# A change to a kernel

A Trainium2 kernel in raw Bass. Each change is traced through the code before it is run; then its result is given, and at the end why.

## The inputs

The reference program's inputs, by name, type and shape:

~~~text
x: float32 [8, 512, 512]
ctx_768: float32 [8, 77, 384]
L0_xattn_Wq: float32 [512, 512]
L0_xattn_Wk: float32 [384, 512]
L0_xattn_Wv: float32 [384, 512]
L0_xattn_Wo: float32 [512, 512]
L0_xattn_bo: float32 [512]
L0_ffn_clip_x: float32 [1]
L0_ffn_clip_down: float32 [1]
L0_ffn_w_gate: float32 [1408, 512]
L0_ffn_w_up: float32 [1408, 512]
L0_ffn_w_down: float32 [512, 1408]
~~~

## The kernel

This version passes the check below. Parts that the changes do not touch are left out, as marked.

~~~python
import concourse.bass as bass
from concourse import mybir
from contextlib import ExitStack
class Chain:
    def __init__(self, nc, ctx):
        self.nc, self.ctx = nc, ctx
        self.sems, self.count = {}, {}
        self.queue = {k: [] for k in ("pe", "act", "dve", "pool", "sp")}
        self.seen = {k: {} for k in self.queue}
    def add(self, engine, fn, waits=(), sig=None, by=1):
        need = []
        for tok in waits:
            if tok is None:
                continue
            name, value = tok
            if self.seen[engine].get(name, 0) < value:
                self.seen[engine][name] = value
                need.append((self.sems[name], value))
        sem = None
        if sig is not None:
            if sig not in self.sems:
                self.sems[sig] = self.ctx.enter_context(self.nc.semaphore(sig))
                self.count[sig] = 0
            sem = self.sems[sig]
            self.count[sig] += by
        self.queue[engine].append((need, fn, sem, by))
        return (sig, self.count[sig]) if sig is not None else None
    def dma(self, engine, out, in_, waits, sig):
        f32, f32r = mybir.dt.float32, mybir.dt.float32r
        out, in_ = (v.bitcast(f32) if v.dtype == f32r else v for v in (out, in_))
        return self.add(engine, lambda e: e.dma_start(out, in_), waits, sig, 16)
    def run(self, engine, e):
        for need, fn, sem, by in self.queue[engine]:
            for s, v in need:
                e.wait_ge(s, v)
            ins = fn(e)
            if sem is not None:
                ins.then_inc(sem, by)
class Tokens(dict):
    def get(self, key):
        return None if isinstance(key, int) and key < 0 else self[key]
def block_kernel(nc, x, xT, ctxT, Wq, Wk, Wv, Wo, bo, clip_x, clip_h, w_gate, w_up, w_down, out):
    f32, f32r, bf16 = mybir.dt.float32, mybir.dt.float32r, mybir.dt.bfloat16
    ALU, ACT, AX = mybir.AluOpType, mybir.ActivationFunctionType, mybir.AxisListType
    NB, L, H, D, I = 8, 77, 8, 512, 1408
    NT, NI = 32, 11
    HL = H * L
    MAGIC = 12582912.0
    EPS = 1e-5
    DEPTH = 6
    ctx = ExitStack()
    with ctx:
        c = Chain(nc, ctx)
        add, dma = c.add, c.dma
        def sb(stack, name, shape, dt=f32):
            return stack.enter_context(nc.sbuf_tensor(name, shape, dt))
        def dram(name, shape, dt):
            return nc.dram_tensor(name, shape, dt, kind="Internal").ap()
        vd = dram("v_halves", (NB * L, 2, D), f32)
# ... lines 60 to 87 left out
        sm8 = sb(ctx, "sm8", [128, 2, H])
        rs8 = sb(ctx, "rs8", [128, 2, H])
        clips = sb(ctx, "clips", [1, 2])
        sge = sb(ctx, "sge", [1, 2])
# ... lines 92 to 100 left out
        xTr = sb(early, "xTr", [128, 4, 512])
        xTs = sb(early, "xTs", [128, 2, 4, 512], f32r)
        XR = 9
        xn = sb(early, "xn", [128, XR, D])
        wos = sb(early, "wos", [128, 2, 4, D], f32r)
        kst = sb(early, "kst", [128, NB, 4, 2 * L])
        setup = ExitStack()
        wkr = sb(setup, "wkr", [128, 3, D])
        ctr = sb(setup, "ctr", [128, 3, NB * L])
        wqr = sb(setup, "wqr", [128, 4, D])
        wks = sb(setup, "wks", [128, 2, 3, D], f32r)
        cts = sb(setup, "cts", [128, 2, 3, NB * L], f32r)
        wvs = sb(setup, "wvs", [128, 2, 3, D], f32r)
        vst = sb(setup, "vst", [128, 2, 2, D], f32r)
        wor = sb(setup, "wor", [128, 4, D])
        wvr = sb(setup, "wvr", [128, 3, D])
        setup.close()
        late = ExitStack()
        UR = 3
        P = sb(late, "P", [128, UR, 640])
        qs = sb(late, "qs", [128, 2, 4, 512])
        RR = 3
        wint = sb(late, "wint", [128, I], bf16)
        wstg = sb(late, "wstg", [128, 2, NI, 128], bf16)
        os_ = sb(late, "os", [128, 2, 4, 512], f32r)
        x1 = sb(late, "x1", [128, RR, D])
        n2 = sb(late, "n2", [128, RR, D])
        vbd = sb(late, "vbd", [128, 2, 8, 128], f32r)
        pts = sb(late, "pts", [128, 2, 5, 512], f32r)
        wraw = sb(late, "wraw", [128, 2, I])
        late.close()
        early.close()
        tail = ExitStack()
        wgu = sb(tail, "wgu", [128, 4 * 2 * I], bf16)
        n2b = sb(tail, "n2b", [128, 2, 4, D])
        qb = sb(tail, "qb", [128, 4, D], bf16)
        nT = sb(tail, "nT", [128, 2, 4, 512], bf16)
        SR = 3
        sil = sb(tail, "sil", [128, SR, 512])
        wd = sb(tail, "wd", [128, NI, D], bf16)
        h = sb(tail, "h", [128, DEPTH, NI, 512])
        tail.close()
        QO = ctx.enter_context(nc.psum_tensor("QO", [128, 1024], f32))
        SP = ctx.enter_context(nc.psum_tensor("SP", [128, 1024], f32))
        PTP = ctx.enter_context(nc.psum_tensor("PTP", [128, 1024], f32))
        WOP = ctx.enter_context(nc.psum_tensor("WOP", [128, 512], f32))
        MI = ctx.enter_context(nc.psum_tensor("MI", [128, 512], f32))
        state = {"use": 0, "banks": [QO[:, 0:512], QO[:, 512:1024], PTP[:, 0:512], PTP[:, 512:1024]],
                 "free": [()] * 4}
        def three(ps, pairs):
            def fn(e):
                n = len(pairs)
                for i, (lh, ll, rh, rl) in enumerate(pairs):
                    e.matmul(ps, lh, rh, start=(i == 0), stop=False)
                    e.matmul(ps, lh, rl, start=False, stop=False)
                    m = e.matmul(ps, ll, rh, start=False, stop=(i == n - 1))
                return m
            return fn
        def qo_bank(pairs_of, width, rows, waits):
            at = state["use"] % len(state["banks"])
            state["use"] += 1
            bank = state["banks"][at][0:rows, 0:width]
            return at, bank, add("pe", three(bank, pairs_of), [*state["free"][at], *waits], "qo_mm")
        def qo_product(pairs_of, width, rows, waits, outs, out_waits):
            at, bank, t = qo_bank(pairs_of, width, rows, waits)
            for k, (view, hi, lo) in enumerate(outs(bank)):
                th = add("act", lambda e, a=hi, b=view: e.activation(a, b, ACT.Copy), [t, *out_waits],
                         "qo_hi")
                tl = add("dve", lambda e, a=lo, b=view, h_=hi: e.tensor_tensor(
                    a, b, h_.bitcast(f32), ALU.subtract), [th, *out_waits], "qo_lo")
                last = (th, tl)
            state["free"][at] = (last[1],)
            return last
        def copy(engine, dst, src, waits, sig):
            if engine == "act":
                return add("act", lambda e: e.activation(dst, src, ACT.Copy), waits, sig)
            return add(engine, lambda e: e.tensor_copy(dst, src), waits, sig)
        def less(engine, dst, a, b, waits, sig):
            return add(engine, lambda e: e.tensor_tensor(dst, a, b.bitcast(f32), ALU.subtract), waits, sig)
        t_wq = dma("sp", wqr[:, :, :], Wq.rearrange("(k p) n -> p k n", p=128), [], "ld_wq")
        t_ctx = dma("sp", ctr[:, :, :], ctxT.rearrange("(k p) n -> p k n", p=128), [], "ld_ctx")
        t_wk = dma("sp", wkr[:, :, :], Wk.rearrange("(k p) n -> p k n", p=128), [], "ld_wk")
        xT_v = xT.rearrange("(k p) n -> p k n", p=128)
        def load_xT(b, waits):
            return dma("sp", xTr[:, :, :], xT_v[:, :, b * 512:(b + 1) * 512], waits, "ld_xT")
        t_xT = {0: load_xT(0, [])}
        t_wv = dma("sp", wvr[:, :, :], Wv.rearrange("(k p) n -> p k n", p=128), [], "ld_wv")
        x_v = x.rearrange("(t p) d -> t p d", p=128)
        t_xn = Tokens()
        def load_xn(n, waits):
            t_xn[n] = dma("sp", xn[:, n % XR, :], x_v[n], waits, f"ld_xn{n % XR}")
        load_xn(0, [])
        t_wo = dma("sp", wor[:, :, :], Wo.rearrange("(k p) n -> p k n", p=128), [], "ld_wo")
# ... lines 194 to 209 left out
        def colsum(e):
            for k in range(4):
                m = e.matmul(WOP[:, :], ones[:, :], wqr[:, k, :], start=(k == 0), stop=(k == 3))
            return m
# ... lines 214 to 220 left out
        def k_part(half, j):
            s = slice(half * 308, half * 308 + 308)
            w = slice(j * 128, j * 128 + 128)
            b4 = slice(4 * half, 4 * half + 4)
            pairs = [(wks[:, 0, k, w], wks[:, 1, k, w], cts[:, 0, k, s], cts[:, 1, k, s])
                     for k in range(3)]
            at, bank, t = qo_bank(pairs, 308, 128, [t_ctxl, t_wkl])
            state["free"][at] = tuple(
                copy(engine, kst[64 * g:64 * g + 64, b4, j, L * g:L * g + L],
                     bank[64 * g:64 * g + 64, :].rearrange("p (b l) -> p b l", b=4), [t, t_kz], "K_" + engine)
                for g, engine in enumerate(("act", "dve")))
            return state["free"][at]
        t_wql, t_xTs = [], {0: []}
        def split_first_xT(k0):
            for k, eng in ((k0, "dve"), (k0 + 1, "pool")):
                t = copy("act", xTs[:, 0, k, :], xTr[:, k, :], [t_xT[0]], "xT_hi")
                t = less(eng, xTs[:, 1, k, :], xTr[:, k, :], xTs[:, 0, k, :], [t], "xT_lo_" + eng)
                t_xTs[0] = t_xTs[0][-1:] + [t]
        split_first_xT(0)
        for m in range(8):
            if m < 4:
                t = add("dve", lambda e, k=m: e.scalar_tensor_tensor(
                    out=wqr[:, k, :], in0=WOP[:, :], scalar=-1.0 / D, in1=wqr[:, k, :],
                    op0=ALU.mult, op1=ALU.add), [t_cs], "wq_c")
            t_kl = k_part(m // 4, m % 4)
            if m < 4:
                t = copy("act", wqs[:, 0, m, :], wqr[:, m, :], [t], "sp_hi")
                t_wql = [less("pool", wqs[:, 1, m, :], wqr[:, m, :], wqs[:, 0, m, :], [t], "wq_lo")]
            elif m == 4:
                split_first_xT(2)
                t_xT[1] = load_xT(1, t_xTs[0])
        t_c = ("wq_c", 4)
        state["banks"] = state["banks"][0:2]
        t_v = Tokens()
        def v_rows(r):
            m = min(128, NB * L - r * 128)
            w = slice(r * 128, r * 128 + m)
            pairs = [(cts[:, 0, k, w], cts[:, 1, k, w], wvs[:, 0, k, :], wvs[:, 1, k, :])
                     for k in range(3)]
            last = qo_product(pairs, 512, m, [t_wvl, t_ctxl], lambda bank: [
                (bank, vst[0:m, r % 2, 0, :], vst[0:m, r % 2, 1, :])], [t_v.get(r - 2)])
            t_v[r] = dma("sp", vd[r * 128:r * 128 + m], vst[0:m, r % 2], list(last), f"st_v{r % 2}")
        t_qh, t_S, t_sub, t_PT, t_PV, t_pl, t_Wo = [Tokens() for _ in range(7)]
        t_vb, t_exp, t_norm, t_r8, t_xb, t_x1, t_x1s, t_n2, t_n2s, t_am, t_mv2, t_r2 = [
            Tokens() for _ in range(12)]
        t_ph = Tokens()
        t_bn1, t_q, t_oss, t_st2, t_wmx, t_wsc = [Tokens() for _ in range(6)]
        def q_chunk(b, m):
            w = slice(m * 128, m * 128 + 128)
            pairs = [(wqs[:, 0, k, w], wqs[:, 1, k, w], xTs[:, 0, k, :], xTs[:, 1, k, :])
                     for k in range(4)]
            at, bank, t_qh[b, m] = qo_bank(pairs, 512, 128, [*t_wql, *t_xTs[b]])
            t_q[b] = copy("act", qs[:, b % 2, m, :], bank,
                          [t_qh[b, m], t_S.get(4 * (b - 2) + 3), t_ctxl, *t_wql], "q_out")
            state["free"][at] = (t_q[b],)
        BLOCKS = [(0, 0), (1, 0), (1, 1), (2, 1), (2, 2), (3, 2), (3, 3), (4, 3)]
        def load_vb(b):
            at = 0
            while at < HL:
                hh, l0, ch, p0 = at // L, at % L, at // 128, at % 128
                n = min(L - l0, 128 - p0)
                blk = BLOCKS.index((ch, hh // 2))
                t = dma("sp", vbd[p0:p0 + n, :, blk, (hh % 2) * 64:(hh % 2) * 64 + 64],
                        vd[b * L + l0:b * L + l0 + n, :, hh * 64:hh * 64 + 64],
                        [t_v[(b * L + L - 1) // 128], t_v[b * L // 128], t_PV.get(b - 1), t_vb["zero"]], "ld_vb")
                at += n
            t_vb[b] = t
        def S(n):
            b, t = n // 4, n % 4
            w = slice(t * 128, t * 128 + 128)
            def fn(e):
                for j in range(4):
                    o = SP[:, (j // 2) * 512 + (j % 2) * 154:(j // 2) * 512 + (j % 2) * 154 + 154]
                    m = e.matmul(o, qs[:, b % 2, j, w], kst[:, b, j, :], start=(j % 2 == 0), stop=True,
                                 skip_group_check=True)
                return m
            t_S[n] = add("pe", fn, [t_q[b], *t_kl, t_sub.get(n - 1)], "S_mm")
        S4 = SP[:, :].rearrange("p (a c) -> p a c", a=2)[:, :, 0:308].rearrange(
            "p a (h l) -> p a h l", h=4)
        t_mx, t_ag1, t_sum, t_rec = [Tokens() for _ in range(4)]
        def soft_max(n):
            mx = mx8[:, n % 2, :].rearrange("p (a h) -> p a h", a=2)
            t_mx[n] = add("dve", lambda e: e.reduce_max(mx, S4, AX.X), [t_S[n], t_sub.get(n - 2)],
                          "sm_max")
        def soft_sub(n):
            u = P[:, n % UR, 0:HL].rearrange("p (a h l) -> p a h l", a=2, h=4)
            mb = mx8[:, n % 2, :].rearrange("p (a h) -> p a h", a=2).unsqueeze(3).broadcast_to(
                [128, 2, 4, L])
            t_sub[n] = add("dve", lambda e: e.tensor_tensor(u, S4, mb, ALU.subtract),
                           [t_mx[n], t_PT.get(n - UR), t_wkl, t_ctxl], "sm_sub")
        def soft_exp(n):
            t_exp[n] = add("act", lambda e: e.activation(P[:, n % UR, 0:HL], P[:, n % UR, 0:HL], ACT.Exp,
                                                         scale=r8[:, n:n + 1]),
                           [t_sub[n], t_r8[n]], "sm_exp")
        def soft_sum(n):
            u = P[:, n % UR, 0:HL].rearrange("p (h l) -> p h l", h=H)
            t_sum[n] = add("dve", lambda e: e.reduce_sum(sm8[:, n % 2, :], u, AX.X), [t_exp[n]], "sm_sum")
        def soft_rec(n):
            t_rec[n] = add("dve", lambda e: e.reciprocal(rs8[:, n % 2, :], sm8[:, n % 2, :]),
                           [t_sum[n], t_norm.get(n - 2)], "sm_rec")
        def soft_norm(n):
            u = P[:, n % UR, 0:HL].rearrange("p (h l) -> p h l", h=H)
            rb = rs8[:, n % 2, :].unsqueeze(2).broadcast_to([128, H, L])
            t_norm[n] = add("pool", lambda e: e.tensor_tensor(u, u, rb, ALU.mult), [t_rec[n]], "sm_nrm")
        def PT(n):
            b, t = n // 4, n % 4
            def fn(e):
                for k in range(5):
                    m = e.transpose(PTP[:, k * 128:k * 128 + 128], P[:, n % UR, k * 128:k * 128 + 128],
                                    identF[:, :])
                return m
            t_PT[n] = add("pe", fn, [t_norm[n], t_pl.get(n - 1), t_pz, t_idF, *t_kl], "PT")
        PT_src = PTP[:, 0:640].rearrange("p (k c) -> p k c", k=5)
        def PT_high(n):
            b, t = n // 4, n % 4
            w = slice(t * 128, t * 128 + 128)
            t_ph[n] = copy("act", pts[:, 0, :, w], PT_src, [t_PT[n], t_PV.get(b - 1), t_wol, t_wvl], "PT_hi")
        def PT_low(n):
            w = slice(n % 4 * 128, n % 4 * 128 + 128)
            t_pl[n] = less("dve", pts[:, 1, :, w], PT_src, pts[:, 0, :, w], [t_ph[n]], "PT_lo")
        def PV(b, j):
            pairs = [(vbd[:, 0, i, :], vbd[:, 1, i, :], pts[:, 0, ch, :], pts[:, 1, ch, :])
                     for i, (ch, jj) in enumerate(BLOCKS) if jj == j]
            last = qo_product(pairs, 512, 128, [t_pl[4 * b + 3], t_vb[b]], lambda bank: [
                (bank, os_[:, 0, j, :], os_[:, 1, j, :])], [t_Wo.get(4 * b - 1)] + t_flat)
            t_oss[b, j] = last[1]
            t_PV[b] = ("qo_mm", c.count["qo_mm"])
        def wo_bank(n):
            return {28: SP[:, 0:512], 29: SP[:, 512:1024], 31: PTP[:, 0:512]}.get(n, WOP[:, :])
        def wo(n):
            b, t = n // 4, n % 4
            w = slice(t * 128, t * 128 + 128)
            free = t_x1.get(n - 1) if n < 28 else (t_sub[31], None, t_x1[27], t_pl[31])[n - 28]
            for j in range(4):
                def fn(e, j=j):
                    e.matmul(wo_bank(n), os_[:, 0, j, w], wos[:, 0, j, :], start=(j == 0), stop=False)
                    e.matmul(wo_bank(n), os_[:, 0, j, w], wos[:, 1, j, :], start=False, stop=False)
                    return e.matmul(wo_bank(n), os_[:, 1, j, w], wos[:, 0, j, :], start=False,
                                    stop=(j == 3))
                t_Wo[n] = add("pe", fn, [t_oss[b, j], t_wol, free, t_c], "Wo_mm")
        def first_stats(n):
            t_bn1[n] = add("dve", lambda e: e.bn_stats(out=bn1[:, n % 2, :], in_=xn[:, n % XR, :]),
                           [t_xn[n]], "st1")
        def first_aggr(n):
            t_ag1[n] = add("dve", lambda e: e.bn_aggr(out=mv1[:, n, :], in_=bn1[:, n % 2, :]),
                           [t_bn1[n]], "ag1")
        def first_scale(n):
            t1 = add("pool", lambda e: e.tensor_scalar(va[:, n:n + 1], mv1[:, n, 1:2], EPS, 64.0,
                                                       ALU.add, ALU.mult), [t_ag1[n]], "va")
            t_r8[n] = add("pool", lambda e: e.tensor_tensor(r8[:, n:n + 1], va[:, n:n + 1], mhalf[:, :],
                                                            ALU.pow), [t1, t_mh], "r8")
        def first_bias(n):
            t_xb[n] = add("pool", lambda e: e.tensor_tensor(xn[:, n % XR, :], xn[:, n % XR, :],
                                                            bob[:, :], ALU.add), [t_bn1[n], t_bo], "xb")
        def residual(n):
            k = n % RR
            t_x1[n] = add("dve", lambda e: e.tensor_tensor(x1[:, k, :], wo_bank(n), xn[:, n % XR, :],
                                                           ALU.add),
                          [t_Wo[n], t_xb[n], t_x1s.get(n - RR), t_n2.get(n - RR)] + t_flat, "x1")
            t_x1s[n] = dma("sp", x1d[n], x1[:, k, :], [t_x1[n]], f"st_x1_{k}")
        def second_stats(n):
            t_st2[n] = add("dve", lambda e: e.bn_stats(out=bn2[:, n % 2, :], in_=x1[:, n % RR, :]),
                           [t_x1[n]], "st2")
        def second_aggr(n):
            t_mv2[n] = add("dve", lambda e: e.bn_aggr(out=mv2[:, n, :], in_=bn2[:, n % 2, :]), [t_st2[n]],
                           "ag2")
        def second_scale(n):
            t1 = add("pool", lambda e: e.tensor_scalar(vb[:, n:n + 1], mv2[:, n, 1:2], EPS, 1.0,
                                                       ALU.add, ALU.mult), [t_mv2[n]], "vb")
            t2 = add("pool", lambda e: e.tensor_tensor(r2[:, n:n + 1], vb[:, n:n + 1], mhalf[:, :],
                                                       ALU.pow), [t1, t_mh], "r2")
            t_r2[n] = add("pool", lambda e: e.tensor_scalar(mr2[:, n:n + 1], mv2[:, n, 0:1],
                                                            r2[:, n:n + 1], -1.0, ALU.mult, ALU.mult),
                          [t2], "mr2")
        def normed(n):
            k = n % RR
            t_n2[n] = add("act", lambda e: e.activation(n2[:, k, :], x1[:, k, :], ACT.Identity,
                                                        bias=mr2[:, n:n + 1], scale=r2[:, n:n + 1]),
                          [t_r2[n], t_n2s.get(n - RR), t_am.get(n - RR)], "n2")
            t_n2s[n] = dma("sp", n2d[n], n2[:, k, :], [t_n2[n]], f"st_n2_{k}")
        def largest(n):
            t_am[n] = add("dve", lambda e: e.tensor_reduce(amx[:, n:n + 1], n2[:, n % RR, :], AX.X,
                                                           ALU.max, apply_absolute_value=True),
                          [t_n2[n]], "amx")
        t_xhs = {}
        def split_hi(b, k):
            t_xhs[b, k] = copy("act", xTs[:, 0, k, :], xTr[:, k, :], [t_xT[b], t_qh[b - 1, 3]], "xT_hi")
        def split_lo(b, k, engine="pool"):
            t = less(engine, xTs[:, 1, k, :], xTr[:, k, :], xTs[:, 0, k, :], [t_xhs[b, k]],
                     "xT_lo_" + engine)
            t_xTs[b] = [u for u in (t_xTs[b] if b in t_xTs else []) if u[0] != t[0]] + [t]
# ... lines 412 to 414 left out
        t_wr, t_wy, t_wb, t_wt, t_we, t_ws, t_wiv = [Tokens() for _ in range(7)]
        t_we["last"] = None
        W_ORDER = [*range(22)]
        for at, tile in ((4, 22), (8, 23), (12, 24), (16, 25)):
            W_ORDER.insert(at, tile)
        def w_row(i):
            i = W_ORDER[i]
            return (wg_v[i], 4) if i < 11 else (wu_v[i - 11], 4) if i < 22 else (wd_v[i - 22], NI)
        def w_load(i):
            src, n = w_row(i)
            t_wr[i] = dma("sp", wraw[:, i % 2, 0:n * 128], src, [t_wb.get(i - 2)],
                          f"ld_w{i % 2}")
        def w_top(i):
            v = wraw[:, i % 2, 0:w_row(i)[1] * 128]
            t_wmx[i] = add("dve", lambda e: e.tensor_reduce(wmx[:, i:i + 1], v, AX.X, ALU.max,
                                                            apply_absolute_value=True), [t_wr[i]], "w_mx")
        def w_scale(i):
            at = W_ORDER[i]
            t_wsc[i] = add("dve", lambda e: e.tensor_scalar_mul(wsc[:, at:at + 1], wmx[:, i:i + 1],
                                                                1.0 / 127.0), [t_wmx[i]], "w_sc")
        def w_inverse(i):
            t_wiv[i] = add("dve", lambda e: e.reciprocal(
                wiv[:, i:i + 1], wsc[:, W_ORDER[i]:W_ORDER[i] + 1]), [t_wsc[i]],
                           "w_iv")
        def w_round(i):
            n = w_row(i)[1]
            v = wraw[:, i % 2, 0:n * 128]
            t_wy[i] = add("act", lambda e: e.activation(v, v, ACT.Identity, bias=magic[:, :],
                                                        scale=wiv[:, i:i + 1]), [t_wiv[i], t_mg], "w_y")
        def w_integer(i):
            n = w_row(i)[1]
            v = wraw[:, i % 2, 0:n * 128]
            t_wb[i] = add("pool", lambda e: e.tensor_scalar(wint[:, 0:n * 128], v, -MAGIC, 1.0, ALU.add,
                                                            ALU.mult), [t_wy[i], t_wt.get(i - 1)], "w_int")
        MIb = MI[:, :].bitcast(bf16)
        PTb = PTP[:, :].bitcast(bf16)
        def w_turn(i, n):
            nb = w_row(i)[1]
            dst = [(MIb if k < 8 else PTb)[:, (k if k < 8 else k + 2) * 128:][:, 0:128] for k in range(nb)]
            def fn(e):
                for k in range(nb):
                    m = e.transpose(dst[k], wint[:, k * 128:k * 128 + 128], identB[:, :])
                return m
            t_wt[i] = add("pe", fn, [t_wb[i], t_idB, t_we.get("last")] + ([t_pl[n - 1]] if nb > 8 else []),
                          "w_tr")
        def w_out(i, n, part):
            nb = w_row(i)[1]
            src, k0, k1, t = ((MIb[:, 0:1024], 0, min(nb, 8), None),
                              (PTb[:, 1280:1664], 8, nb, t_PT.get(n) if nb > 8 else None))[part]
            t_we["last"] = add("act", lambda e: e.activation(
                wstg[:, i % 2, k0:k1, :], src[:, 0:(k1 - k0) * 128].rearrange("p (k c) -> p k c", c=128),
                ACT.Copy), [t_wt[i], t, t_ws.get(i - 2)], "w_ev")
            if part == 1:
                return
            at = W_ORDER[i]
            out_ = wgud[:, :, at * 128:at * 128 + 128] if at < 22 else wdd[:, :, (at - 22) * 128:(at - 21) * 128]
            t_ws[i] = dma("sp", out_, wstg[:, i % 2, 0:nb, :], [t_we["last"]], f"st_w{i % 2}")
        for k in range(3):
            t = copy("act", wvs[:, 0, k, :], wvr[:, k, :], [t_wv], "wv_hi")
            t_wvl = less("dve", wvs[:, 1, k, :], wvr[:, k, :], wvs[:, 0, k, :], [t], "wv_lo")
        first_stats(0)
        first_aggr(0)
        first_scale(0)
        t_woh = copy("act", wos[:, 0], wor[:, :, :], [t_wo], "wo_hi")
        t_wol = None
        for m in range(4):
            q_chunk(0, m)
            if m in (1, 2):
                first_stats(m)
                first_aggr(m)
                first_scale(m)
        t_wol = less("pool", wos[:, 1], wor[:, :, :], wos[:, 0], [t_woh], "wo_lo")
        t_pz = add("pool", lambda e: e.memset(P[:, :, HL:640], 0.0), [t_ctxl, t_wkl], "c_pz")
        v_rows(0)
        S(0)
        soft_max(0)
        soft_sub(0)
        soft_exp(0)
        soft_sum(0)
        soft_rec(0)
        soft_norm(0)
        v_rows(1)
        S(1)
        soft_max(1)
        soft_sub(1)
        for k in range(4):
            split_hi(1, k)
            split_lo(1, k, ("dve", "pool")[k % 2])
        v_rows(2)
        soft_exp(1)
        for n in range(4, XR):
            load_xn(n, [])
        t_sge = add("act", lambda e: e.activation(sge[:, :], clips[:, :], ACT.Exp, scale=-1.0),
                    [t_clip], "sg_e")
        t_sg = add("dve", lambda e: e.tensor_scalar_add(sgp[:, :], sge[:, :], 1.0), [t_sge], "sg_p")
        t_sg = add("dve", lambda e: e.reciprocal(sg[:, :], sgp[:, :]), [t_sg], "sg")
        DEFER = (1, 2)
        def attend(s):
            b, t = s // 4, s % 4
            on = {"s": s + 1 < NT, "x": s + 3 < NT, "wo": s >= 5, "n2": s >= 6, "am": s >= 7, "w": 1 <= s < 27,
                  "turn": 2 <= s < 28, "pv": t == 0 and b >= 1}
            big = on["turn"] and w_row(s - 2)[1] > 8
            def when(key, fn, *args):
                if on[key]:
                    fn(*args)
            def x_in():
                if s + 4 >= XR and s + 4 < NT:
                    load_xn(s + 4, [t_x1.get(s + 4 - XR)])
            def turned():
                if big:
                    w_turn(s - 2, s)
                PT(s)
                if big:
                    w_out(s - 2, s, 1)
                PT_high(s)
                if big:
                    w_out(s - 2, s, 0)
            if s < 26 and s != 2:
                w_load(s)
            if t == 0 and b + 2 < NB:
                t_xT[b + 2] = load_xT(b + 2, t_xTs[b + 1])
            late_low = s - 1 >= 0 and (s - 1) % 4 in DEFER
            if t == 0:
                when("x", first_stats, s + 3)
                when("w", w_top, s - 1)
                when("x", first_aggr, s + 3)
                when("w", w_scale, s - 1)
                when("x", first_scale, s + 3)
                when("wo", wo, s - 5)
                when("wo", residual, s - 5)
                x_in()
                when("w", w_inverse, s - 1)
                when("pv", PV, b - 1, 0)
                when("wo", second_stats, s - 5)
                when("wo", second_aggr, s - 5)
                when("wo", second_scale, s - 5)
                when("pv", PV, b - 1, 1)
                if s > 0:
                    S(s + 1)
                    soft_max(s + 1)
                    soft_sub(s + 1)
                when("pv", PV, b - 1, 2)
                if s > 0:
                    soft_exp(s + 1)
                if big:
                    w_turn(s - 2, s)
                PT(s)
                when("am", largest, s - 7)
                when("s", soft_sum, s + 1)
                when("s", soft_rec, s + 1)
                when("pv", PV, b - 1, 3)
                if 1 <= b < NB:
                    load_vb(b)
                if big:
                    w_out(s - 2, s, 1)
                PT_high(s)
                if big:
                    w_out(s - 2, s, 0)
                if t not in DEFER:
                    PT_low(s)
                when("w", w_round, s - 1)
            elif t < 3:
                when("s", S, s + 1)
                if s == 1:
                    v_rows(4)
                when("s", soft_max, s + 1)
                if late_low:
                    PT_low(s - 1)
                if s >= 29:
                    wo(s - 5)
                    residual(s - 5)
                when("s", soft_sub, s + 1)
                when("s", soft_exp, s + 1)
                if s >= 29:
                    second_stats(s - 5)
                when("am", largest, s - 7)
                when("w", w_top, s - 1)
                when("s", soft_sum, s + 1)
                when("w", w_scale, s - 1)
                when("s", soft_rec, s + 1)
                when("w", w_inverse, s - 1)
                if b + 1 < NB:
# ... lines 597 to 677 left out
            if more:
                for k in range(2 if s == 2 else 3):
                    split_lo(b + 2, k)
                when("w", w_integer, s - 1)
            else:
                when("w", w_integer, s - 1)
                if t != 0:
                    when("wo", second_scale, s - 5)
                    when("x", first_scale, s + 3)
                if s == 1:
                    t_vb["zero"] = add("pool", lambda e: e.memset(vbd[:, :, :, :].bitcast(f32), 0.0),
                                       [t_v[4], t_v[3], t_wol], "c_vz")
                when("x", first_bias, s + 3)
            if more:
                when("wo", second_scale, s - 5)
                when("x", first_scale, s + 3)
                when("x", first_bias, s + 3)
            if t == 3 and 1 <= b and b + 2 < NB:
                q_chunk(b + 2, 0)
            if s == 0:
                q_chunk(1, 0)
            if s == 1:
                w_load(2)
        t_nl = {}
        def load_n2(b, waits):
            for tt in range(4):
                t_nl[b, tt] = dma("sp", n2b[:, b % 2, tt, :], n2d[4 * b + tt], waits, f"ld_n2b{b % 2}{tt}")
        t_dgs = []
        def spread_scale():
            def fn(e):
                for r in range(4):
                    m = e.matmul(MI[:, r * 128:r * 128 + 128], ones[:, :],
                                 wraw[:, 0, r * 128:r * 128 + 128], start=True, stop=True)
                return m
            t = add("pe", fn, [*t_dgs, t_we["last"]], "sd_mm")
            t_dgs.append(copy("dve", sdb[:, :], MI[:, :], [t], "sdb"))
        for s in range(32):
            attend(s)
            if s == 1:
                t_flat = [t_v[4], t_v[3], t_wol, ("qo_mm", c.count["qo_mm"])]
                load_vb(0)
            if s == 28:
                for r in range(4):
                    dgt = wraw[:, 0, r * 128:r * 128 + 128]
                    t = add("dve", lambda e, r=r, dgt=dgt: e.tensor_scalar_mul(
                        dgt, identF[:, :], wsc[:, 22 + r:23 + r]),
                        [t_idF, t_wsc[25], t_wb[24], t_wb[25]], "dg")
                t_dgs.append(t)
            if s == 31:
                gone = [t_S[31], t_q[7], t_ws[24], t_ws[25]]
                t_wgu = dma("sp", wgu[:, :], wgud.rearrange("p k n -> p (k n)"), gone, "ld_wgu")
        t_sdb = t_dgs[-1]
        wo(27)
        normed(26)
        residual(27)
        second_stats(27)
        PV(7, 0)
        second_aggr(27)
        second_scale(27)
        PV(7, 1)
        PV(7, 2)
        largest(25)
        PV(7, 3)
        largest(26)
        for n in range(28, NT):
            wo(n)
            normed(n - 1)
            residual(n)
            second_stats(n)
            second_aggr(n)
            second_scale(n)
            if n > 28:
                largest(n - 2)
            if n == 30:
                load_n2(0, gone[:2] + [t_n2s[tt] for tt in range(4)])
# ... lines 753 to 755 left out
        load_n2(1, gone[:2] + [t_n2s[4 + tt] for tt in range(4)])
        add("act", lambda e: e.activation(warm[:, :], sge[:, :], ACT.Silu), [t_sge], "warm")
        def keep_clock(n):
            def fn(e):
                for _ in range(n):
                    m = e.matmul(WOP[:, 0:128], ones[:, :], ones[:, :], start=True, stop=True)
                return m
            add("pe", fn, [t_x1[30]])
        def whole_scale(which, src, waits):
            keep_clock(20 if which == 0 else 8)
            a = add("dve", lambda e: e.reduce_max(gcol[:, which:which + 1], src, AX.X), waits, "g_col")
            a = add("pe", lambda e: e.transpose(MI[0:1, 0:128], gcol[:, which:which + 1], identF[:, :]),
                    [a, t_sdb], "g_tr")
            keep_clock(4)
            a = add("dve", lambda e: e.reduce_max(gtop[:, which:which + 1], MI[0:1, 0:128], AX.X),
                    [a], "g_top")
            a = add("dve", lambda e: e.tensor_scalar(gsc[:, which, 0:1], gtop[:, which:which + 1],
                                                     sg[:, which:which + 1], 1.0 / 127.0, ALU.mult,
                                                     ALU.mult), [a, t_sg], "g_s")
            a = add("dve", lambda e: e.reciprocal(gsc[:, which, 1:2], gsc[:, which, 0:1]), [a], "g_s")
            a = add("pe", lambda e: e.matmul(MI[:, 256:258], ones[0:1, :], gsc[:, which, :],
                                             start=True, stop=True), [a], "g_mm")
            keep_clock(10)
            return copy("dve", g2[:, which, :], MI[:, 256:258], [a], "g_out")
# ... lines 780 to 782 left out
        PB = PTP[:, :].bitcast(bf16)
# ... lines 784 to 786 left out
        def quant_y(b, tt):
            v = n2b[:, b % 2, tt, :]
            if b == 0 and tt % 2 == 0:
                t_xy[4 * b + tt] = add("dve", lambda e: e.tensor_scalar(
                    v, v, g2[:, 0, 1:2], MAGIC, ALU.mult, ALU.add), [t_nl[b, tt], t_g1], "x_y0")
            else:
                t_xy[4 * b + tt] = add("act", lambda e: e.activation(
                    v, v, ACT.Identity, bias=magic[:, :], scale=g2[:, 0, 1:2]), [t_nl[b, tt], t_g1], "x_y")
        def quant_top(b, tt):
            n = 4 * b + tt
            t_q1[n] = add("dve", lambda e: e.tensor_scalar(qb[:, tt, :], n2b[:, b % 2, tt, :], -MAGIC,
                                                           127.0, ALU.add, ALU.min),
                          [t_xy[n], t_qt.get(n - 4)] + flown, "x_q")
        def quant_low(b, tt):
            n = 4 * b + tt
            t_qd[n] = add("dve", lambda e: e.tensor_scalar_max(qb[:, tt, :], qb[:, tt, :], -128.0),
                          [t_q1[n]], "x_q2")
        def turn(b, tt, engine="act"):
            n = 4 * b + tt
            def fn(e):
                for k in range(4):
                    m = e.transpose(PB[:, (n % 2) * 1024 + k * 128:(n % 2) * 1024 + k * 128 + 128],
                                    qb[:, tt, k * 128:k * 128 + 128], identB[:, :])
                return m
            t_qt[n] = add("pe", fn, [t_qd[n], t_nT.get(n - 2)], "x_tr")
            t_nT[n] = copy(engine, nT[:, b % 2, :, tt * 128:tt * 128 + 128],
                           PB[:, (n % 2) * 1024:(n % 2) * 1024 + 512].rearrange("p (k c) -> p k c", k=4),
                           [t_qt[n], t_u.get((b - 2) * NI + NI - 1)] + flown,
                           "x_T_" + engine)
        def ffn(b, ic):
# ... lines 817 to 820 left out
            def prod(ps, col):
                def fn(e):
                    for k in range(4):
                        m = e.matmul(ps, wv_[:, k, col:col + 128], nT[:, b % 2, k, :], start=(k == 0),
                                     stop=(k == 3))
                    return m
                return fn
# ... lines 828 to 875 left out
        def load_x1(m):
            n = 4 * order[m // 4] + m % 4
            t_xl1[m] = dma("sp", xo[:, m % 4, :], x1d[n],
                           [t_oa.get(m - 4), t_x1s[n], t_q1[31]], f"ld_x1b{m % 4}")
# ... lines 880 to 898 left out
        def finish_h():
            if halfway:
                i, p, qv, a = halfway.pop()
                done[i, p] = add("dve", lambda e: e.tensor_scalar_max(qv, qv, -128.0), [a], "h_q2")
        def load_h(i, p):
            k0, k1 = parts_of[NB - 1][p]
            t_back[i, p] = dma("sp", h[:, where[i], k0:k1, :].rearrange("p k n -> p (k n)"),
                               hd[i][:, k0 * 512:k1 * 512], [done[i, len(parts_of[i]) - 1], t_sp[i]],
                               f"ld_h{i}{p}")
        down_bank = [QO[:, 0:512], QO[:, 512:1024], SP[:, 0:512], SP[:, 512:1024], PTP[:, 0:512],
                     PTP[:, 512:1024], WOP[:, :], MI[:, :]]
        def down_part(i, tt, p):
            m = 4 * i + tt
            ps = down_bank[m % 8]
            k0, k1 = parts_of[i][p]
            def fn(e):
                for k in range(k0, k1):
                    mm = e.matmul(ps, hq[:, i % 2, k, tt * 128:tt * 128 + 128], wd[:, k, :],
                                  start=(k == 0), stop=(k == NI - 1))
                return mm
            t_dn[m] = add("pe", fn, [done[i, p], t_wdl, t_om.get(m - 8), t_g2], "dn_mm")
# ... lines 920 to 961 left out
        def _(e):
            c.run("sp", e)
        @block.gpsimd
        def _(e):
            c.run("pool", e)
        @block.scalar
        def _(e):
            c.run("act", e)
        @block.vector
        def _(e):
            c.run("dve", e)
        @block.tensor
        def _(e):
            c.run("pe", e)
def kernel(**inputs):
# ... lines 977 to 991 left out
    args = [nc.dram_tensor(k, a.shape, mb.dt.from_np(a.dtype), kind="ExternalInput").ap()
            for k, a in arrays.items()]
    args.append(nc.dram_tensor("out_0", (4096, 512), mb.dt.float32, kind="ExternalOutput").ap())
# ... lines 995 to 998 left out
~~~

## The check

Each version is built for the chip and then run in the instruction-level simulator with its race detector on. The run must end, and the outputs must be finite and agree with the reference within bounds. A version can fail by a data race, a semaphore race, a deadlock, NaN or inf, wrong values, a read of memory that it has not written, or a refusal by the build. The simulator fills memory that was never written with NaN and refuses most reads of bytes that still belong to an earlier tile.

## Change 1, to the kernel above

~~~diff
--- before.py
+++ after.py
@@ -116,8 +116,9 @@
         wvr = sb(setup, "wvr", [128, 3, D])
         setup.close()
         late = ExitStack()
-        UR = 3
-        P = sb(late, "P", [128, UR, 640])
+        UR = 2
+        P = sb(late, "P", [128, UR, HL])
+        PN = sb(late, "PN", [128, UR, 640])
         qs = sb(late, "qs", [128, 2, 4, 512])
         RR = 3
         wint = sb(late, "wint", [128, I], bf16)
@@ -125,7 +126,7 @@
         os_ = sb(late, "os", [128, 2, 4, 512], f32r)
         x1 = sb(late, "x1", [128, RR, D])
         n2 = sb(late, "n2", [128, RR, D])
-        vbd = sb(late, "vbd", [128, 2, 8, 128], f32r)
+        vbd = sb(late, "vbd", [128, 2, 5, 128], f32r)
         pts = sb(late, "pts", [128, 2, 5, 512], f32r)
         wraw = sb(late, "wraw", [128, 2, I])
         late.close()
@@ -265,6 +266,7 @@
             Tokens() for _ in range(12)]
         t_ph = Tokens()
         t_bn1, t_q, t_oss, t_st2, t_wmx, t_wsc = [Tokens() for _ in range(6)]
+        t_dgs = []
         def q_chunk(b, m):
             w = slice(m * 128, m * 128 + 128)
             pairs = [(wqs[:, 0, k, w], wqs[:, 1, k, w], xTs[:, 0, k, :], xTs[:, 1, k, :])
@@ -273,17 +275,15 @@
             t_q[b] = copy("act", qs[:, b % 2, m, :], bank,
                           [t_qh[b, m], t_S.get(4 * (b - 2) + 3), t_ctxl, *t_wql], "q_out")
             state["free"][at] = (t_q[b],)
-        BLOCKS = [(0, 0), (1, 0), (1, 1), (2, 1), (2, 2), (3, 2), (3, 3), (4, 3)]
+        M0 = 64
+        M1 = L - M0
         def load_vb(b):
-            at = 0
-            while at < HL:
-                hh, l0, ch, p0 = at // L, at % L, at // 128, at % 128
-                n = min(L - l0, 128 - p0)
-                blk = BLOCKS.index((ch, hh // 2))
-                t = dma("sp", vbd[p0:p0 + n, :, blk, (hh % 2) * 64:(hh % 2) * 64 + 64],
-                        vd[b * L + l0:b * L + l0 + n, :, hh * 64:hh * 64 + 64],
-                        [t_v[(b * L + L - 1) // 128], t_v[b * L // 128], t_PV.get(b - 1), t_vb["zero"]], "ld_vb")
-                at += n
+            waits = [t_v[(b * L + L - 1) // 128], t_v[b * L // 128], t_PV.get(b - 1), t_vb["zero"]]
+            for hh in range(H):
+                c0, j = hh % 2 * 64, hh // 2
+                for p0, blk, l0, l1 in ((c0, j, 0, M0), (16 * hh, 4, M0, L)):
+                    t = dma("sp", vbd[p0:p0 + l1 - l0, :, blk, c0:c0 + 64],
+                            vd[b * L + l0:b * L + l1, :, hh * 64:hh * 64 + 64], waits, "ld_vb")
             t_vb[b] = t
         def S(n):
             b, t = n // 4, n % 4
@@ -307,7 +307,7 @@
             mb = mx8[:, n % 2, :].rearrange("p (a h) -> p a h", a=2).unsqueeze(3).broadcast_to(
                 [128, 2, 4, L])
             t_sub[n] = add("dve", lambda e: e.tensor_tensor(u, S4, mb, ALU.subtract),
-                           [t_mx[n], t_PT.get(n - UR), t_wkl, t_ctxl], "sm_sub")
+                           [t_mx[n], t_norm.get(n - UR), t_wkl, t_ctxl], "sm_sub")
         def soft_exp(n):
             t_exp[n] = add("act", lambda e: e.activation(P[:, n % UR, 0:HL], P[:, n % UR, 0:HL], ACT.Exp,
                                                          scale=r8[:, n:n + 1]),
@@ -320,13 +320,16 @@
                            [t_sum[n], t_norm.get(n - 2)], "sm_rec")
         def soft_norm(n):
             u = P[:, n % UR, 0:HL].rearrange("p (h l) -> p h l", h=H)
-            rb = rs8[:, n % 2, :].unsqueeze(2).broadcast_to([128, H, L])
-            t_norm[n] = add("pool", lambda e: e.tensor_tensor(u, u, rb, ALU.mult), [t_rec[n]], "sm_nrm")
+            for at, l0, l1, pitch in ((0, 0, M0, 64), (512, M0, L, 16)):
+                to = PN[:, n % UR, at:at + H * pitch].rearrange("p (h l) -> p h l", h=H)[:, :, 0:l1 - l0]
+                rb = rs8[:, n % 2, :].unsqueeze(2).broadcast_to([128, H, l1 - l0])
+                t_norm[n] = add("pool", lambda e, to=to, rb=rb, l0=l0, l1=l1: e.tensor_tensor(
+                    to, u[:, :, l0:l1], rb, ALU.mult), [t_rec[n], t_PT.get(n - UR), t_pz], "sm_nrm")
         def PT(n):
             b, t = n // 4, n % 4
             def fn(e):
                 for k in range(5):
-                    m = e.transpose(PTP[:, k * 128:k * 128 + 128], P[:, n % UR, k * 128:k * 128 + 128],
+                    m = e.transpose(PTP[:, k * 128:k * 128 + 128], PN[:, n % UR, k * 128:k * 128 + 128],
                                     identF[:, :])
                 return m
             t_PT[n] = add("pe", fn, [t_norm[n], t_pl.get(n - 1), t_pz, t_idF, *t_kl], "PT")
@@ -338,26 +341,52 @@
         def PT_low(n):
             w = slice(n % 4 * 128, n % 4 * 128 + 128)
             t_pl[n] = less("dve", pts[:, 1, :, w], PT_src, pts[:, 0, :, w], [t_ph[n]], "PT_lo")
+        pv_at = {}
+        def PV_rest(b):
+            banks = []
+            for j in range(2):
+                at = state["use"] % 2
+                state["use"] += 1
+                banks.append((at, state["banks"][at], state["free"][at]))
+            banks.append((None, MI[:, :], (t_we["last"], *t_dgs[1:])))
+            banks.append((None, WOP[:, :], (t_x1.get(4 * b - 1),)))
+            pv_at[b] = banks
+            def fn(e):
+                for i, (hv, hp) in enumerate(((0, 0), (0, 1), (1, 0))):
+                    for j in range(4):
+                        q = slice(32 * j, 32 * j + 32)
+                        m = e.matmul(banks[j][1], vbd[q, hv, 4, :], pts[q, hp, 4, :], start=(i == 0), stop=False)
+                return m
+            add("pe", fn, [t_pl[4 * b + 3], t_vb[b], *(t for bank in banks for t in bank[2])], "qo_mm")
         def PV(b, j):
-            pairs = [(vbd[:, 0, i, :], vbd[:, 1, i, :], pts[:, 0, ch, :], pts[:, 1, ch, :])
-                     for i, (ch, jj) in enumerate(BLOCKS) if jj == j]
-            last = qo_product(pairs, 512, 128, [t_pl[4 * b + 3], t_vb[b]], lambda bank: [
-                (bank, os_[:, 0, j, :], os_[:, 1, j, :])], [t_Wo.get(4 * b - 1)] + t_flat)
-            t_oss[b, j] = last[1]
-            t_PV[b] = ("qo_mm", c.count["qo_mm"])
+            at, bank, _ = pv_at[b][j]
+            def fn(e):
+                e.matmul(bank, vbd[:, 0, j, :], pts[:, 0, j, :], start=False, stop=False)
+                e.matmul(bank, vbd[:, 0, j, :], pts[:, 1, j, :], start=False, stop=False)
+                return e.matmul(bank, vbd[:, 1, j, :], pts[:, 0, j, :], start=False, stop=True)
+            t_PV[b] = add("pe", fn, [], "qo_mm")
+            hi, lo = os_[:, 0, j, :], os_[:, 1, j, :]
+            waits = [t_Wo.get(4 * b - 1)] + t_flat
+            th = add("act", lambda e: e.activation(hi, bank, ACT.Copy), [t_PV[b], *waits], "qo_hi")
+            t_oss[b, j] = add("dve", lambda e: e.tensor_tensor(lo, bank, hi.bitcast(f32), ALU.subtract),
+                              [th, *waits], "qo_lo")
+            if j < 2:
+                state["free"][at] = (t_oss[b, j],)
+            elif j == 2:
+                t_we["last"] = t_oss[b, j]
         def wo_bank(n):
             return {28: SP[:, 0:512], 29: SP[:, 512:1024], 31: PTP[:, 0:512]}.get(n, WOP[:, :])
         def wo(n):
             b, t = n // 4, n % 4
             w = slice(t * 128, t * 128 + 128)
-            free = t_x1.get(n - 1) if n < 28 else (t_sub[31], None, t_x1[27], t_pl[31])[n - 28]
+            free = t_x1.get(n - 1) if n < 28 else (t_sub[31], None, t_oss[7, 3], t_pl[31])[n - 28]
             for j in range(4):
                 def fn(e, j=j):
                     e.matmul(wo_bank(n), os_[:, 0, j, w], wos[:, 0, j, :], start=(j == 0), stop=False)
                     e.matmul(wo_bank(n), os_[:, 0, j, w], wos[:, 1, j, :], start=False, stop=False)
                     return e.matmul(wo_bank(n), os_[:, 1, j, w], wos[:, 0, j, :], start=False,
                                     stop=(j == 3))
-                t_Wo[n] = add("pe", fn, [t_oss[b, j], t_wol, free, t_c], "Wo_mm")
+                t_Wo[n] = add("pe", fn, [t_oss[b, 3 if t == 0 else j], t_wol, free, t_c], "Wo_mm")
         def first_stats(n):
             t_bn1[n] = add("dve", lambda e: e.bn_stats(out=bn1[:, n % 2, :], in_=xn[:, n % XR, :]),
                            [t_xn[n]], "st1")
@@ -484,7 +513,7 @@
                 first_aggr(m)
                 first_scale(m)
         t_wol = less("pool", wos[:, 1], wor[:, :, :], wos[:, 0], [t_woh], "wo_lo")
-        t_pz = add("pool", lambda e: e.memset(P[:, :, HL:640], 0.0), [t_ctxl, t_wkl], "c_pz")
+        t_pz = add("pool", lambda e: e.memset(PN[:, :, 512:640], 0.0), [t_ctxl, t_wkl], "c_pz")
         v_rows(0)
         S(0)
         soft_max(0)
@@ -544,25 +573,26 @@
                 when("wo", residual, s - 5)
                 x_in()
                 when("w", w_inverse, s - 1)
+                if s > 0:
+                    S(s + 1)
+                    soft_max(s + 1)
+                    soft_sub(s + 1)
+                when("pv", PV_rest, b - 1)
                 when("pv", PV, b - 1, 0)
+                if s > 0:
+                    soft_exp(s + 1)
                 when("wo", second_stats, s - 5)
                 when("wo", second_aggr, s - 5)
                 when("wo", second_scale, s - 5)
                 when("pv", PV, b - 1, 1)
-                if s > 0:
-                    S(s + 1)
-                    soft_max(s + 1)
-                    soft_sub(s + 1)
                 when("pv", PV, b - 1, 2)
-                if s > 0:
-                    soft_exp(s + 1)
+                when("s", soft_sum, s + 1)
+                when("s", soft_rec, s + 1)
+                when("pv", PV, b - 1, 3)
                 if big:
                     w_turn(s - 2, s)
                 PT(s)
                 when("am", largest, s - 7)
-                when("s", soft_sum, s + 1)
-                when("s", soft_rec, s + 1)
-                when("pv", PV, b - 1, 3)
                 if 1 <= b < NB:
                     load_vb(b)
                 if big:
@@ -702,7 +732,6 @@
         def load_n2(b, waits):
             for tt in range(4):
                 t_nl[b, tt] = dma("sp", n2b[:, b % 2, tt, :], n2d[4 * b + tt], waits, f"ld_n2b{b % 2}{tt}")
-        t_dgs = []
         def spread_scale():
             def fn(e):
                 for r in range(4):
@@ -731,6 +760,7 @@
         normed(26)
         residual(27)
         second_stats(27)
+        PV_rest(7)
         PV(7, 0)
         second_aggr(27)
         second_scale(27)
~~~

### Trace

1. Hunks, in order.
- SBUF: `UR` 3 to 2, `P` becomes `[128, 2, 616]`, new `PN` `[128, 2, 640]`, `vbd` loses three blocks. All are in `late`.
- `t_dgs` is created earlier.
- `BLOCKS` goes; `load_vb` uses blocks 0..3 for 64 rows of each head and block 4 for the 13 left.
- `soft_sub` waits on `t_norm.get(n - UR)` instead of `t_PT`.
- `soft_norm` writes `PN` in two Pool instructions; `PT` reads `PN`.
- `PV_rest` opens four groups in two QO banks, `MI` and `WOP`; `PV` finishes them.
- `wo` waits on `t_oss[7, 3]` for n=30 and on `t_oss[b, 3]` when t is 0.
- `t_pz` clears `PN[:, :, 512:640]`.
- `attend` at t==0 is reordered, and `PV_rest(7)` is added at the end.

2. Space and addresses. `late` opens after `setup.close()`, with the same `early` tensors still held, so both start at one base. Bytes per partition in `setup`: `wkr` 0–6144, `ctr` –13536, `wqr` –21728, `wks` –34016, `cts` –48800, `wvs` –61088, `vst` –69280, `wor` –77472, `wvr` –83616. All sizes are multiples of 32, so small padding does not move them.

3. Old `late`: `P` 0–7680, `qs` –24064, `wint` –26880, `wstg` –32512, `os` –48896, `x1` –55040, `n2` –61184, `vbd` –69376, `pts` –89856, `wraw` –101120. The printed waits fit this map: `P` waits for `t_wkl, t_ctxl`; `vbd` for `t_v[4], t_v[3], t_wol`; `pts` for `t_wol, t_wvl`, being wholly above `vst`.
New `late`: `P` 0–4928, `PN` –10048, `qs` –26432, `wint` –29248, `wstg` –34880, `os` –51264, `x1` –57408, `n2` –63552, `vbd` –68672, `pts` –89152, `wraw` –100416. The sum falls by 704 bytes, so there is no space refusal. Each moved tensor has new neighbours below it.

4. `PN` lies over `wkr` and `ctr`. Its first writer is `t_pz`, after `t_ctxl, t_wkl`, and each `soft_norm` waits for `t_pz`. This is ordered.

5. `qs` reaches 26432, over `ctr`, `wqr` and part of `wks`. `q_out` waits for `t_qh`, `t_ctxl`, `t_wql`. The K products that read `wks` are earlier PE matmuls; the Trainium skill's TensorE page says MATMULs complete in program order, so `t_qh` covers them.

6. `wstg` now touches `cts` at 34016–34880. That is the end of slot 1, starting at 32064. Odd rows have four blocks, 1024 bytes, since the eleven-block rows are at 4, 8, 12 and 16. The overlap is not even written. Closed.

7. `os` and `x1` lie over `cts` and `wvs`; both writers wait for `t_flat`, which holds the `qo_mm` count after `v_rows(4)`. `n2` now covers `vst` 61088–63552; `normed` waits for `t_r2`, which follows `x1`, which waited for `t_v[4]` and `t_v[3]`, the last stores of both `vst` slots. `vbd` at 63552–68672 is cleared only after `t_v[4], t_v[3]`. These hold.

8. Does anything order `pts` after `vst`? `pts` now starts at 68672 and `vst` ends at 69280: 608 bytes shared. `vst` slot 1 is 65184–69280, its low half 67232–69280. `pts[:, 0, :, 0:128]`, chunk 0, is 68672–69184, which is columns 360 to 487 of `vst[:, 1, 1, :]`.
The first writer of `pts` is `PT_high(0)`: waits `[t_PT[0], t_PV.get(-1), t_wol, t_wvl]`, where the second is None. `t_PT[0]` waits for `t_norm[0]`, `t_pz`, `t_idF`, `t_kl`. None carries `st_v1`.

9. Users of slot 1: `v_rows(1)` in the prologue has DVE write the low half, then `dma("sp", vd[...], vst[0:m, 1], ...)` read all of it. `v_rows(2)` waits only for `t_v[0]`. Row group 3 uses slot 1 again; its call is in left-out lines, but `t_v[3]` is used after `attend(1)`, so it exists by then. Two placements matter. Issued before `PT_high(0)`, its ACT copy would wait for `t_v[1]`, yet its own store, `t_v[3]`, still reads the bytes that `PT_high(0)` writes with no wait. Issued after it, the store of group 1 is unordered with `PT_high(0)`, and the DVE low half of group 3 then overwrites live `pts` bytes of n=0. No placement puts both stores ahead of `PT_high(0)`, unless an unseen ACT wait on the last store did so, and the old map needed none. The store is a DMA and ACT is a separate engine; the Trainium skill's DMA page gives only the full completion semaphore as order. The fault stands, on SBUF bytes.

10. Is the same true for later subtiles? For n=1, chunk 0 starts at 69184 and ends at 69696, again touching `vst` up to 69280, 96 bytes. `PT_high(1)` has no `st_v` wait either.

11. `PN` contents: heads fill 0:512 at pitch 64 with 64 values each; the tail has 13 of 16 per head, and the three others stay zero from `t_pz`. `vbd` block 4 holds rows `16 * hh`, so `q = 32j..32j+31` has heads 2j and 2j+1, matching columns by `hh % 2`. The unused rows were cleared. Values agree.

12. `soft_sub(n)` into `P` slot n%2 waits for `t_norm[n-2]`, the last reader. `soft_norm` waits for `t_PT[n-2]` before refilling `PN`. Pool signals twice with the same semaphore, and the later value is kept; both halves of a `PT` read are covered.

13. `PV_rest` sends each row tile to its own bank: `banks[j]`, j by row group. The Trainium skill's PSUM page forbids different row tiles in one bank at once, and these are apart. Each bank opens with `start=(i == 0)` and continues with `start=False`; no other `start` falls in `MI` or `WOP` between, as `wo(s-5)` precedes it and `w_turn` follows `PV(…, 3)`. `w_turn` waits on `t_we["last"]`, set to the j=2 low part. The next `wo`, t=0, waits for `t_oss[b, 3]` before reusing `WOP`. n=30 waits for `t_oss[7, 3]`. Closed.

14. Forecast. The bank plan and softmax buffers trace through. The moved `pts` base does not: `PT_high(0)` writes bytes of `vst` slot 1 that a V store and a later V split still use, with waits only on `wor` and `wvr` readers. It arises early, on SBUF bytes, in any schedule as a missing order; corrupted values would be a consequence. The race detector should report it first.

Verdict before the run: it fails with a data race (chance of passing: 6 in 100).

### Result

The version failed with a data race.

~~~text
RaceCondition: Single-core race (core 0)
WRITE(pts) without proper synchronization with prior op READ(vst) that updates st_v1 to 16, but this WRITE only waited on st_v1 >= 0. The prior op is SDMA packets on HWDGE queue of SP (qSPDynamicHW) engines 0,1,2,3,4,5,6,7,8,9,10,11,12,13,14,15 (#13 on engine 0).
Prior Instruction I-71 :  SP DMACopy wait:S[qo_lo]>=2 out=[dt.float32@v_halves_set+131072:[[1024, 128], [1, 1024]]] in=[dt.float32@vst_set+1024:[[2048, 128], [1, 1024]]] queue=qSPDynamicHW mode=Copy oob_is_err=True cce_op=AluOpType.bypass single_packet=False ant_dge_precooked=True  update:S[st_v1]+=16
Current Instruction I-1513 : ACT Activation wait:S[wv_lo]>=3 out=[dt.float32r@pts_set:[[5120, 128], [512, 5], [1, 128]]] in=[dt.float32@PTP_set:[[1024, 128], [1, 640]], 0, 1, 0] func=ActivationFunctionType.Copy  update:S[PT_hi]++1
~~~

## Trying a fix

Steps 8 and 9 found this fault. I-71 is the `st_v1` store reading `vst_set+1024`, slot 1; I-1513 is `PT_high(0)` writing `pts`, having waited on `st_v1 >= 0`. The repair must lift `pts` by at least 608 bytes; 704 restores its old base.

~~~diff
--- before.py
+++ after.py
@@ -128,4 +128,5 @@
         n2 = sb(late, "n2", [128, RR, D])
         vbd = sb(late, "vbd", [128, 2, 5, 128], f32r)
+        sb(late, "vgap", [128, 176])
         pts = sb(late, "pts", [128, 2, 5, 512], f32r)
         wraw = sb(late, "wraw", [128, 2, I])
~~~

The gap of 176 floats puts `pts` back at 69376, above the end of `vst` at 69280, so only `wor` and `wvr` lie below it and `t_wol` and `t_wvl` cover both. `wraw` returns to 89856 and the total to 101120, which fitted before. The remaining risk is a second fault hidden by the early stop: the shared banks of `PV_rest`, or left-out `tail` waits over the moved `n2`. The printed waits make success likelier than not. Chance of passing: 77 in 100.

The patched version passed the check.

The pass confirms that lifting `pts` clear of `vst` removes the fault, and no second fault showed in the check; the patched version was not run on a chip. The patch cures by address and adds no wait. It gives up the 704 bytes that the change saved. "The repair must lift `pts`" is too strong: issuing `v_rows(3)` before `PT_high(0)`, with a wait there on `t_v[3]`, would also order them. The try's worry over `tail` rested on left-out lines.

## Why change 1 failed

The race detector's rule decides: a write must be ordered after an earlier DMA read of its bytes, for example by its own wait on that DMA's semaphore or through another instruction that waited on it; here nothing ordered `PT_high(0)` after the `st_v1` store. Before the change, `pts` began 96 bytes above the end of `vst`, so that order was not needed.

A chip would be harmed: group 3's DVE low half, later than `PT_high(0)`, overwrites bytes that `PV(0, 0)` reads. That is derived from the code, not run. The group 1 store may well be finished by then.

The trace in hindsight. The forecast was right. Steps 8 and 9 decided it, and they hold. Step 9 rested on the left-out call of `v_rows(3)` and kept two placements open; the message's `st_v1 >= 0` settles the second, after `PT_high(0)` on ACT. Its allowance for an unseen ACT wait is settled too: there was none. The sums in steps 2, 3, 8 and 10 recount the same. The last sentence of step 3 is too wide: of the tensors that moved, only `wstg` and `pts` come to lie over a `setup` tensor that they did not touch before, and `wraw` lies above all of `setup`. The patched version's pass agrees with steps 12 and 13 on the softmax buffers and the bank plan.

To carry over. When resizing buffers in a stack that reuses an earlier stack's addresses, recompute every later tensor's base, and check that each first write is ordered, by its own waits or through earlier ones, after every DMA or engine access of the old bytes it now covers, even if the total shrinks.
